# A change to a kernel

A Trainium2 kernel in raw Bass. Each change is traced through the code before it is run; then its result is given, and at the end why.

## The kernel

This version passes the check below. Parts that the changes do not touch are left out, as marked.

~~~python
from contextlib import ExitStack
import concourse.bass as bass
from concourse import mybir
F32 = mybir.dt.float32
U32 = mybir.dt.uint32
I32 = mybir.dt.int32
ALU = mybir.AluOpType
ACT = mybir.ActivationFunctionType
AX = mybir.AxisListType
P = 128
B, L, D = 2, 2048, 128
BLOCKS = B * L // P
PER = BLOCKS // B
H, DK, DV = 4, 16, 32
QK = H * DK
CH = 32
SUB = 16
NC = P // CH
# ... lines 19 to 21 left out
E = 8
EPS = 1e-5
# ... lines 24 to 26 left out
def take(nc, name):
    TAKEN.append(nc.alloc_semaphore(name))
    return TAKEN[-1]
# ... lines 30 to 41 left out
GROUPS = B * PER // 4
# ... lines 43 to 49 left out
def span_of(g):
    at = (g % B) * L + (g // B) * 512
    return slice(at, at + 512)
# ... lines 53 to 69 left out
    to, of = halves(now.rearrange("p (b h) c -> p b h c", b=B)), halves(all_steps)
# ... lines 71 to 74 left out
def stage_project(nc, io, sb):
    with ExitStack() as st:
        def tmp(name, shp):
            return st.enter_context(nc.sbuf_tensor(name, shp, F32))
        def sem(name):
            return take(nc, name)
        def bank(name, shp):
            return st.enter_context(nc.psum_tensor(name, shp, F32))
        x, vk, kq, kqT, gk, gateT, mb, ident = (sb[n] for n in ("r", "vk", "kq", "kqT", "gk", "gateT", "mb", "ident"))
        mask_s, eye, ones_h = sb["mask_s"], sb["eye"], sb["ones_h"]
# ... lines 85 to 88 left out
        sq = own[:, 9 * 256:11 * 256].rearrange("p (n c) -> p n c", n=4)
# ... lines 90 to 99 left out
        wT, b_q, b_k, b_v, b_o, tri, of_j, of_jd, b_qj, S = (sb["l_" + n] for n in (
            "wT", "b_q", "b_k", "b_v", "b_o", "tri", "of_j", "of_jd", "b_qj", "S"))
# ... lines 102 to 107 left out
        x_in, w_in, cw_in = [sem(f"x_in{g}") for g in range(GROUPS)], sem("w_in"), sem("cw_in")
        const, masks = sem("p_const"), sem("p_masks")
        xT_ps, xT_sb, taps, conv_done, h_done = (sem(n) for n in ("xT_ps", "xT_sb", "taps", "conv_done", "h_done"))
        proj, gate_ps, gate_done, squared, tanhed, v_done = (sem(n) for n in ("proj", "gate_ps", "gate_done", "squared", "tanhed", "v_done"))
        sums, guess, root, normed, n_step = (sem(n) for n in ("sums", "guess", "root", "normed", "n_step"))
# ... lines 113 to 119 left out
        with nc.Block() as block:
# ... lines 121 to 158 left out
            def _(pool):
                made = 0
                def keep_where(ap, base, pattern, mult, op=ALU.is_ge, fill=0.0):
                    nonlocal made
                    pool.wait_ge(const, made)
                    pool.affine_select(out=ap, in_=ap, compare_op=op, fill=fill, base=base, pattern=pattern,
                                       channel_multiplier=mult).then_inc(const, 1)
# ... lines 166 to 173 left out
                made = 7
# ... lines 175 to 184 left out
                for ap, base, pattern, mult, at in ((tri2[:, :, :], 0, [[-LC, 2], [0, LC]], 1, 2), (of_head[:, :], 0, [[-DH, NH]], 1, 2),
                                                    (tri2[:, :, :], 0, [[LC, 2], [1, LC]], -1, 3), (of_head[:, :], DH - 1, [[DH, NH]], -1, 4)):
                    pool.wait_ge(l_const, at)
                    pool.affine_select(out=ap, in_=ap, compare_op=ALU.is_ge, fill=0.0, base=base, pattern=pattern,
                                       channel_multiplier=mult).then_inc(l_const, 1)
                pool.memset(S[:, :, 1, 3, 1], 0.0)
                def scale_rows(g):
# ... lines 192 to 194 left out
                    pool.tensor_tensor(gb[:, :, :, :], steps_of(gk, g)[:, :, :, SUB:CH], spread(mb[:, s, :, 1], SUB), ALU.mult).then_inc(a_step, 1)
# ... lines 196 to 200 left out
                for g in range(GROUPS + 2):
# ... lines 202 to 213 left out
                    if 1 <= g <= GROUPS:
                        pool.wait_ge(normed, g)
                        pool.tensor_copy(steps_of(vk, g - 1)[:, :, :, DV:RW], kqn[(g - 1) % 2][:, :, 0, :, 0:DK]).then_inc(k_copied, 1)
# ... lines 217 to 219 left out
            def _(pe):
# ... lines 221 to 269 left out
                pe.wait_ge(w_in, 16 * 5)
# ... lines 271 to 290 left out
            def _(act):
# ... lines 292 to 305 left out
                for g in range(GROUPS + 2):
# ... lines 307 to 314 left out
                    if g < GROUPS:
# ... lines 316 to 318 left out
                        act.activation(sq[:, :, :].rearrange("p (a j) c -> p a j c", a=2), kq_of(g)[:, :, :, 0:QKW], ACT.Square).then_inc(squared, 1)
# ... lines 320 to 324 left out
                        act.activation(th[:, :, :].rearrange("p (a j) h -> p a j h", a=2), kq_of(g)[:, :, :, QKW:QKW + H], ACT.Tanh, scale=0.5).then_inc(tanhed, 1)
                        act.activation(steps_of(vk, g)[:, :, :, 0:DV], psV[:, :, :].rearrange("p n (h c) -> p n h c", h=H), ACT.Copy).then_inc(v_done, 1)
                        act.wait_ge(gate_ps, g + 1)
                        act.activation(gateT[:, span_of(g)], psG[:, :], ACT.Silu).then_inc(gate_done, 1)
# ... lines 329 to 341 left out
            def _(dve):
                def convolve(g):
                    out, b, at = conv[g % 2][:, :], g % B, 512 * (g // B)
# ... lines 345 to 347 left out
                    nc.vector.tensor_scalar(out, xT[:, b, at:at + 512], cw[:, 0:1], None, ALU.mult).then_inc(taps, 1)
# ... lines 349 to 352 left out
                def normalise(g):
                    dve.wait_ge(squared, g + 1)
                    nc.vector.tensor_reduce(n2[:, :], sq[:, :, :].rearrange("p n (h c) -> p (n h) c", c=DK), AX.X, ALU.add).then_inc(sums, 1)
# ... lines 356 to 359 left out
                def scale_kq(g):
                    dve.wait_ge(root, NEWTON * g + NEWTON)
# ... lines 362 to 377 left out
                nc.vector.tensor_reduce(eye[:, :], ident[:, :].rearrange("p (c l) -> p l c", c=NC), AX.X, ALU.add).then_inc(masks, 1)
# ... lines 379 to 409 left out
DH = D // NH
HALF = PER // 2 * P
def half_of(dram, b, u):
    at = b * L + u * HALF
    return dram[at:at + HALF]
# ... lines 415 to 422 left out
def invert_step(eng, m, A, T, prod, step):
# ... lines 424 to 426 left out
    pr = prod[:, 0:H * rows * cols].rearrange("p (h j i) -> p h j i", h=H, j=cols)
    if m:
        eng.wait_ge(step, 2 * m)
# ... lines 430 to 436 stand in the diff
        def sem(name):
            return take(nc, name)
        def bank(name, shp):
            return st.enter_context(nc.psum_tensor(name, shp, F32))
        vk, kq, kqT, gk, mb, tinv, oT = (sb[n] for n in ("vk", "kq", "kqT", "gk", "mb", "tinv", "oT"))
# ... lines 442 to 445 left out
        y0, zz, uw = (tmp(n, [P, B * H * RW + CH]) for n in ("y0", "zz", "uw"))
        on = [tmp(f"on{i}", [P, NC, B, 2 * CH]) for i in range(2)]
        mt, qe = tmp("mt", [P, NC, B, CH]), tmp("qe", [P, B, NC, CH])
        S = tmp("S", [P, NC, B, DV])
        psY = bank("d_psY", [P, 2, 512])
        psC, psS, psO = bank("d_psC", [P, NC, 512]), bank("d_psS", [P, B, DV]), bank("d_psO", [P, B, P])
        vk_in, kq_in, gk_in, y_ps, y_sb, z_ps, z_sb, w_ps, uw_done, c_ps, on_done, qe_done, s_ps, s_sb, o_ps, const = (
# ... lines 453 to 459 stand in the diff
            return slice(c * CH, (c + 1) * CH)
        def key(c):
            return slice(c * CH, c * CH + DK)
# ... lines 463 to 472 left out
        def y_of(bh):
            return slice(nth_of(bh) * RW, (nth_of(bh) + 1) * RW)
        def z_of(bh):
            return slice(HALF_W + nth_of(bh) * RW, HALF_W + (nth_of(bh) + 1) * RW)
        with nc.Block() as block:
            @block.sync
            def _(sp):
                for i in range(2):
                    sp.wait_ge(a_stored[i], 16 * GROUPS // 2)
# ... lines 482 to 484 left out
                for t in range(1, PER):
# ... lines 486 to 489 left out
                    if t == 8:
                        sp.wait_ge(t_stored, 16 * B)
                        for b in range(B):
                            sp.dma_start(tinv[:, b * PER + PER // 2:(b + 1) * PER], half_of(io["t_dram"], b, 1).rearrange("(n p) c -> p n c", p=P)).then_inc(back, 16)
                    if t == 9:
                        sp.dma_start(wo[:, :], io["L0_Wo"][:, :]).then_inc(o_in, 16)
# ... lines 496 to 501 stand in the diff
                    sp.dma_start(vk_now[:, :, :].rearrange("p h c -> p (h c)"), vk[:, t].rearrange("p b h c -> p (b h c)")).then_inc(vk_in, 16)
                    sp.wait_ge(z_ps, t)
                    load_now(sp, gk_now[:, :, :], gk[:, t], gk_in)
                    if t >= 2:
                        sp.wait_ge(c_ps, t - 1)
                        load_now(sp, kq_now[:, :, :], kq[:, t - 1], kq_in)
                sp.wait_ge(c_ps, PER - 1)
                load_now(sp, kq_now[:, :, :], kq[:, PER - 1], kq_in)
# ... lines 510 to 515 stand in the diff
                for t in range(PER):
                    if t == PER // 2:
                        pool.wait_ge(back, 16 * B)
                    for i, used in ((0, y_ps), (1, w_ps)):
                        if t:
                            pool.wait_ge(used, t)
                        for b in range(B):
                            n = t + b * PER
# ... lines 524 to 532 left out
                        pool.wait_ge(t_set, 1 + H)
                    if t == 1:
                        pool.wait_ge(a_in, 16 * B)
                    if 1 <= t < 6:
# ... lines 537 to 548 stand in the diff
                    for bh in IN_TURN:
                        for c in range(NC):
                            mm = nc.tensor.matmul(psY[row(place(c, bh % H)), side(bh), y_of(bh)], tb[i][:, bh // H, bh % H].rearrange("p s i -> p (s i)")[row(c)],
                                                  right(bh)[row(c)], start=True, stop=True)
# ... lines 553 to 560 left out
                def across(t, start):
# ... lines 562 to 565 left out
                    for bh in IN_TURN:
                        for c in range(NC):
                            at = key(place(c, bh % H))
# ... lines 569 to 575 left out
                def per_chunk(t, b):
# ... lines 577 to 579 left out
                    for h in range(H):
                        bh, at = b * H + h, seat(b * H + h)
# ... lines 582 to 585 left out
                    for h in range(H):
                        bh, at = b * H + h, seat(b * H + h)
# ... lines 588 to 591 left out
                    for h in range(H):
                        bh, at = b * H + h, seat(b * H + h)
# ... lines 594 to 599 left out
                def scan(t, c):
                    if c == 0:
                        pe.wait_ge(qe_done, t + 1)
                    else:
                        pe.wait_ge(s_sb, NC * (t + 1) + c + 1)
# ... lines 605 to 612 left out
                    mm.then_inc(o_ps, 1)
# ... lines 614 to 629 left out
                pe.wait_ge(uw_done, PER)
                per_chunk(PER - 1, 0)
                scan(PER - 2, 3)
                per_chunk(PER - 1, 1)
                for c in range(NC):
                    scan(PER - 1, c)
            @block.scalar
            def _(act):
                def collect(t):
                    act.wait_ge(qe_done, t + 1)
                    act.activation(on[t % 2][:, :, :, :], psC[:, :, 0:B * P].rearrange("p c (b l) -> p c b l", b=B)[:, :, :, RW:RW + 2 * CH], ACT.Copy)\
                        .then_inc(on_done, 1)
                for t in range(PER):
                    act.wait_ge(y_ps, t + 1)
                    if t:
                        act.wait_ge(uw_done, t)
                    act.activation(wide(y0), psY[:, :, 0:HALF_W], ACT.Copy).then_inc(y_sb, 1)
                    act.wait_ge(z_ps, t + 1)
# ... lines 648 to 653 stand in the diff
                def state(t, c):
                    dve.wait_ge(s_ps, NC * t + c + NC)
                    if c == 0:
                        dve.wait_ge(on_done, t + 1)
                    dve.wait_ge(o_ps, NC * t + c + 1)
                    nc.vector.tensor_tensor(S[:, (c + 1) % NC], psS[:, :, :], on[t % 2][:, c, :, 0:CH], ALU.add).then_inc(s_sb, 1)
                def outputs(t):
# ... lines 661 to 667 stand in the diff
                    nc.vector.tensor_tensor(mt[:, :, :, 0:DK], eye[:, 0:DK].unsqueeze(1).unsqueeze(1).broadcast_to([P, NC, B, DK]),
                                            c_out[:, :, :, 0:DK], ALU.subtract)
                    q = kqT[:, t:t + PER + 1:PER, 1].rearrange("p b (c l) -> p c b l", c=NC)
# ... lines 671 to 673 left out
                dve.sem_inc(s_sb, NC + 1)
                for t in range(PER + 1):
                    if t >= 2:
                        for c in range(1, NC):
# ... lines 678 to 681 left out
                    if t < PER:
                        dve.wait_ge(w_ps, t + 1)
                        dve.wait_ge(y_sb, t + 1)
                        nc.vector.tensor_tensor(wide(uw), wide(y0), psY[:, :, 0:HALF_W], ALU.subtract).then_inc(uw_done, 1)
                    if t:
                        state(t - 1, 0)
# ... lines 688 to 694 stand in the diff
        def sem(name):
            return take(nc, name)
# ... lines 697 to 713 stand in the diff
            return t[:, span_of(g)]
        o_flat = oT[:, :, :].rearrange("p b l -> p (b l)")
        SETS = [(0, 2), (2, 4), (4, 6), (6, 7), (7, 8)]
        LAST_OF = {hi - 1: i for i, (lo, hi) in enumerate(SETS)}
        with nc.Block() as block:
            @block.sync
            def _(sp):
                sp.dma_start(w["wa"][:, :, :], io["L0_ffn_w1"].rearrange("e d f -> d e f")).then_inc(w_in, 16)
                sp.dma_start(w["wb"][:, :, :], io["L0_ffn_w2"].rearrange("e (f p) d -> p (e f) d", p=P)).then_inc(w_in, 16)
                sp.dma_start(w["b2"][:, :, :], io["L0_ffn_b2"].unsqueeze(0).broadcast_to([P, E, D])).then_inc(w_in, 16)
                for i, name in enumerate(("L1_ffn_W1", "L1_ffn_W3")):
                    f = io[name].shape[2]
                    sp.dma_start(v["wac"][:, :, i * f:(i + 1) * f], io[name].rearrange("e d f -> d e f")).then_inc(v_in, 16)
# ... lines 727 to 754 stand in the diff
                    act.activation(sd[:, lo:hi], ve[:, lo:hi], ACT.Sqrt).then_inc(rooted, 1)
                def normalise(g):
                    act.wait_ge(stat_done, [i for i, (lo, hi) in enumerate(SETS) if lo <= g < hi][0] + 1)
                    for k in range(4):
                        n = blocks_of(g).start + k
                        ins = act.activation(x[:, n], r[:, n], ACT.Identity, scale=rstd[:, g, k:k + 1], bias=shift[:, g, k:k + 1])
                    ins.then_inc(n_done, 1)
                def copy(g):
                    act.wait_ge(t_ps, g + 1)
# ... lines 764 to 777 stand in the diff
                        normalise(g - 4)
                    if g >= 5:
# ... lines 780 to 790 stand in the diff
                        pe.wait_ge(r_done, g - 1)
                    for k in range(4):
                        mm = nc.tensor.matmul(psO[g % 2][:, k * P:(k + 1) * P], channels(gateT, g)[:, k * P:(k + 1) * P], wn[:, :], start=True, stop=True)
                    mm.then_inc(o_ps, 1)
# ... lines 795 to 800 left out
                    mm.then_inc(t_ps, 1)
                def choose(g):
                    pe.wait_ge(t_sb, g + 1)
# ... lines 804 to 817 stand in the diff
                        turn(g - 3)
# ... lines 819 to 827 stand in the diff
                    nc.vector.tensor_tensor(r[:, s], r[:, s], psO[g % 2][:, :].rearrange("p (k d) -> p k d", k=4), ALU.add).then_inc(r_done, 1)
                def tally(g):
                    dve.wait_ge(r_done, g + 1)
# ... lines 831 to 833 left out
                def spread_of(i):
# ... lines 835 to 843 left out
                    nc.vector.tensor_scalar(m2[:, lo:hi], m2[:, lo:hi], 1.0 / D, EPS, ALU.mult, ALU.add).then_inc(s_step, 1)
# ... lines 845 to 847 left out
                def finish(i):
# ... lines 849 to 851 left out
                    nc.vector.reciprocal(rstd[:, lo:hi], sd[:, lo:hi]).then_inc(s_step, 1)
                    dve.wait_ge(s_step, hi + steps + 1)
                    nc.vector.scalar_tensor_tensor(shift[:, lo:hi], mean[:, lo:hi], -0.5, rstd[:, lo:hi], ALU.mult, ALU.mult).then_inc(stat_done, 1)
# ... lines 855 to 865 stand in the diff
                        finish(LAST_OF[g])
                dve.wait_ge(l_ps, GROUPS)
                nc.vector.tensor_copy(logits[:, :, :].rearrange("p (b n) e -> p b n e", b=B), psL[:, :, :, :])
# ... lines 869 to 874 left out
def newton_dve(dve, y, t, x, done, base):
    for i in range(0, 9, 3):
        if i:
            dve.wait_ge(done, base + i)
        dve.tensor_tensor(t, y, y, ALU.mult).then_inc(done, 1)
        dve.wait_ge(done, base + i + 1)
        dve.scalar_tensor_tensor(t, t, -0.5, x, ALU.mult, ALU.mult).then_inc(done, 1)
        dve.wait_ge(done, base + i + 2)
        dve.scalar_tensor_tensor(y, t, 1.5, y, ALU.add, ALU.mult).then_inc(done, 1)
    dve.wait_ge(done, base + 9)
TILES = (B * L + E * (P - 1)) // P
def stage_single(nc, io, sb, tag, w_in, wa, wb, b2):
    F = io["L0_ffn_w1"].shape[2]
    NF = F // P
    PACK = 8
    WORDS = -(-TILES // PACK)
    ROWS, LEAD, DEEP, WDEEP, LAG = 8, 4, 3, 4, 9
    CUT = 8
    with ExitStack() as st:
        def tmp(name, shp, dt=F32):
            return st.enter_context(nc.sbuf_tensor(f"{tag}_{name}", shp, dt))
        def sem(name):
            return take(nc, f"{tag}_{name}")
        def bank(name, shp):
            return st.enter_context(nc.psum_tensor(f"{tag}_{name}", shp, F32))
# ... lines 900 to 903 left out
        before, ones = tmp("before", [P, P], F16), tmp("ones", [P, P], F16)
# ... lines 905 to 907 left out
        count, ends, first, one = (tmp(n, [P, E]) for n in ("count", "ends", "first", "one"))
# ... lines 909 to 916 left out
        row = [tmp(f"row{i}", [P, XW]) for i in range(ROWS)]
# ... lines 918 to 923 left out
        power, ve, rs = tmp("power", [P, 1]), tmp("ve", [P, TILES]), tmp("rs", [P, TILES])
# ... lines 925 to 927 left out
        const, step, exped, weighed, selected, counted, upto_done, placed, split, hot, hot_col, found, decoded, numbered, packed, read, stored = (sem(n) for n in (
            "const", "step", "exped", "weighed", "selected", "counted", "upto_done", "placed", "split", "hot", "hot_col", "found", "decoded", "numbered", "packed",
            "read", "stored"))
        b1_in, b1_ps, b1_done, y_done, var, spread_of, rooted = (sem(n) for n in ("b1_in", "b1_ps", "b1_done", "y_done", "var", "spread_of", "rooted"))
        up_in = [sem(f"up_in{i}") for i in range(WDEEP)]
        row_in = [sem(f"row_in{i}") for i in range(ROWS)]
        x_ps, x_sb, h_ps, h_done, y_ps, z_done, n_done, sent = (sem(n) for n in (
# ... lines 935 to 938 left out
        def expert(eng, g):
            at = eng.value_load(words[0:1, g // PACK:g // PACK + 1], min_val=0, max_val=2 ** 24 - 1) if g % PACK == 0 else expert.word[eng]
# ... lines 941 to 945 left out
        with nc.Block() as block:
            @block.sync
            def _(sp):
# ... lines 949 to 952 left out
                sp.wait_ge(w_in, 16 * 3)
# ... lines 954 to 967 left out
            def _(pool):
# ... lines 969 to 981 left out
                pool.affine_select(out=before[:, :], in_=before[:, :], compare_op=ALU.is_ge, fill=0.0, base=-1, pattern=[[1, P]],
                                   channel_multiplier=-1)
                pool.affine_select(out=tri[:, :], in_=tri[:, :], compare_op=ALU.is_ge, fill=0.0, base=-1, pattern=[[1, BLOCKS + 1]],
                                   channel_multiplier=-1).then_inc(const, 1)
                for j in range(PACK):
                    pool.wait_ge(const, 2 + j)
                    pool.affine_select(out=pack[:, :], in_=pack[:, :], compare_op=ALU.not_equal, fill=float(E ** j), base=-j,
                                       pattern=[[-PACK, WORDS]], channel_multiplier=1).then_inc(const, 1)
# ... lines 990 to 1004 left out
                def root(g):
                    pool.wait_ge(var, g + 1)
                    pool.tensor_scalar(ve[:, g:g + 1], mv[:, g, 1:2], EPS, None, ALU.add).then_inc(spread_of, 1)
                    pool.wait_ge(spread_of, g + 1)
                    pool.tensor_tensor(rs[:, g:g + 1], ve[:, g:g + 1], power[:, :], ALU.pow).then_inc(rooted, 1)
# ... lines 1010 to 1017 left out
            def _(pe):
# ... lines 1019 to 1059 left out
                pe.wait_ge(w_in, 16 * 3)
# ... lines 1061 to 1072 left out
            def _(act):
# ... lines 1074 to 1082 left out
                def gelu(g):
# ... lines 1084 to 1087 left out
                    for f in range(NF):
                        act.activation(hT[g % DEEP][:, f], psH[g % 3][:, f], ACT.Gelu, bias=b1[:, bass.ds(who * NF + f, 1)]).then_inc(h_done, 1)
# ... lines 1090 to 1098 left out
            def _(dve):
# ... lines 1100 to 1115 left out
                v.reciprocal(xe[:, :, D], den[:, :]).then_inc(weighed, 1)
# ... lines 1117 to 1166 left out
def stage_attend(nc, io, sb, router, br_in):
    C, R = LC, 4
    NJ = NH // R
    UNITS = 2 * R
    G = GROUPS
    with ExitStack() as st:
        def tmp(name, shp):
            return st.enter_context(nc.sbuf_tensor(f"l_{name}", shp, F32))
        def sem(name):
            return take(nc, f"l_{name}")
        def bank(name, shp):
            return st.enter_context(nc.psum_tensor(f"l_{name}", shp, F32))
        xe, ident, slot, logits = sb["xe"], sb["ident"], sb["slot"], sb["logits"]
        wT, b_q, b_k, b_v, b_o, tri, of_j, of_jd, b_qj, vw, S = (sb["l_" + n] for n in (
            "wT", "b_q", "b_k", "b_v", "b_o", "tri", "of_j", "of_jd", "b_qj", "vw", "S"))
        xT, xs, z, oT = tmp("xT", [D, 4, P]), tmp("xs", [D, 4, P]), tmp("z", [P, 4, D]), tmp("oT", [D, 4, 2, C])
# ... lines 1183 to 1197 left out
        a_ps, a_sb, d_ps, d_sb, s_sb, q_half, o_ps, o_sb, y_ps, z_done, stat, var, rooted, inv, shifted, xn_done, t_ps, t_sb, l_ps, l_sb = (sem(n) for n in (
# ... lines 1199 to 1204 left out
        def state_of(g, c):
            at = g // B % 2
# ... lines 1207 to 1213 left out
        with nc.Block() as block:
# ... lines 1215 to 1235 left out
            def _(pe):
# ... lines 1237 to 1287 left out
                def attend(g, k):
# ... lines 1289 to 1298 left out
                    for j in range(NJ):
                        for r in range(R):
                            for ch in range(2):
                                at = 4 * DH * (1 + NJ * r + j) - DH * j
# ... lines 1303 to 1389 left out
                def root(g):
                    act.wait_ge(var, g + 1)
                    act.activation(sd[:, :], ve[:, :], ACT.Sqrt).then_inc(rooted, 1)
# ... lines 1393 to 1492 left out
def stage_chain(nc, io, sb, tag, v_in, br_in, wac, wb):
# ... lines 1494 to 1503 left out
    with ExitStack() as st:
        def tmp(name, shp, dt=F32):
            return st.enter_context(nc.sbuf_tensor(f"{tag}_{name}", shp, dt))
        def sem(name):
            return take(nc, f"{tag}_{name}")
        def sems(name, n=2):
            return [sem(f"{name}{i}") for i in range(n)]
        def bank(name, shp):
            return st.enter_context(nc.psum_tensor(f"{tag}_{name}", shp, F32))
# ... lines 1513 to 1523 left out
        before, ones = tmp("before", [P, P], F16), tmp("ones", [P, P], F16)
        tri = tmp("tri", [BLOCKS, BLOCKS + 1])
        upto = tmp("upto", [BLOCKS, BLOCKS + 1, PAIRS], F16)
        n_of, ends, first, one, here = (tmp(n, [P, PAIRS]) for n in ("n_of", "ends", "first", "one", "here"))
# ... lines 1528 to 1537 left out
        row = flat_row[:, 0:BLOCKS * XW].rearrange("p (t c) -> p t c", c=XW)
# ... lines 1539 to 1542 left out
        power, ve, rs, shift = tmp("power", [P, 1]), *(tmp(n, [P, BLOCKS]) for n in ("ve", "rs", "shift"))
# ... lines 1544 to 1571 left out
        with nc.Block() as block:
# ... lines 1573 to 1588 left out
            def _(pool):
                pool.iota(rank[:, :], pattern=[[-1, E]], base=E, channel_multiplier=0, allow_small_or_imprecise_dtypes=True)
                at = 0
                pool.memset(holds[:, :, :], 0.0).then_inc(const, 1)
                for a in range(E - 1):
                    n, base = E - 1 - a, E * (E - a)
                    pool.iota(pair_no[:, at:at + n], pattern=[[1 if a % 2 else -1, n]], base=base + 1 if a % 2 else base + n,
                              channel_multiplier=0, allow_small_or_imprecise_dtypes=True)
# ... lines 1597 to 1611 left out
                pool.affine_select(out=before[:, :], in_=before[:, :], compare_op=ALU.is_ge, fill=0.0, base=-1, pattern=[[1, P]],
                                   channel_multiplier=-1)
                pool.affine_select(out=tri[:, :], in_=tri[:, :], compare_op=ALU.is_ge, fill=0.0, base=-1, pattern=[[1, BLOCKS + 1]],
                                   channel_multiplier=-1).then_inc(const, 1)
                held, at = holds[:, :, :].rearrange("p e q -> p (e q)"), 0
# ... lines 1617 to 1643 left out
                def root(t):
                    pool.wait_ge(var, t + 1)
                    pool.tensor_scalar(ve[:, t:t + 1], mv[:, t, 1:2], EPS, None, ALU.add).then_inc(rooted, 1)
                    pool.wait_ge(rooted, 2 * t + 1)
                    pool.tensor_tensor(rs[:, t:t + 1], ve[:, t:t + 1], power[:, :], ALU.pow).then_inc(rooted, 1)
                    pool.wait_ge(rooted, 2 * t + 2)
                    pool.tensor_scalar(shift[:, t:t + 1], mv[:, t, 0:1], rs[:, t:t + 1], -1.0, ALU.mult, ALU.mult).then_inc(shifted, 1)
# ... lines 1651 to 1656 left out
                at = 0
# ... lines 1658 to 1667 left out
            def _(pe):
# ... lines 1669 to 1716 left out
                pe.wait_ge(v_in, 16 * 3)
# ... lines 1718 to 1730 left out
            def _(act):
# ... lines 1732 to 1734 left out
                def gate(i):
                    act.wait_ge(h_ps, i + 1)
                    if i >= 2:
                        act.wait_ge(h_done, i - 1)
                    act.activation(pre[i % 2][:, :, :], psH[i % 3][:, 0:NF], ACT.Silu).then_inc(silu, 1)
                def normalise(t):
                    act.wait_ge(shifted, t + 1)
                    act.activation(row[:, t, 0:D], row[:, t, 0:D], ACT.Identity, scale=rs[:, t:t + 1], bias=shift[:, t:t + 1]).then_inc(n_done, 1)
# ... lines 1743 to 1755 left out
            def _(dve):
# ... lines 1757 to 1787 left out
                v.reciprocal(rcp[:, :], den[:, :]).then_inc(recip, 1)
# ... lines 1789 to 1831 left out
                def add(i, at, t):
# ... lines 1833 to 1836 left out
                    v.scalar_tensor_tensor(z, psY[i % 3][:, 0:D], flat_row[:, bass.ds(t * XW + at + D, 1)], z, ALU.mult, ALU.add).then_inc(z_done, 1)
# ... lines 1838 to 1841 left out
                dve.wait_ge(v_in, 16 * 3)
# ... lines 1843 to 1856 left out
def build(nc, io):
# ... lines 1858 to 1860 left out
    with ExitStack() as ctx:
        def keep(name, shp):
            return ctx.enter_context(nc.sbuf_tensor(name, shp, F32))
        sb = {"ident": keep("ident", [P, P]), "r": keep("r", [P, BLOCKS, D])}
        io["outs0"] = nc.dram_tensor("outs0_dram", [TILES * P, D], F32, kind="Internal").ap()
        io["xe_dram"] = nc.dram_tensor("xe_dram", [B * L, XW], F32, kind="Internal").ap()
        sb["spare"], sb["ones_h"] = keep("spare", [P, 2 * B * L]), keep("ones_h", [P, H])
        for n, shp in (("wT", [D, 4, D]), ("b_q", [D, 1]), ("b_k", [D, 1]), ("b_v", [P, D]), ("b_o", [P, D]), ("tri", [P, LC]), ("of_j", [P, 4]),
# ... lines 1869 to 1876 stand in the diff
                return steps.enter_context(nc.sbuf_tensor(name, shp, F32))
            sb["vk"], sb["kq"], sb["gk"] = step("vk", [P, PER, B, H, RW]), step("kq", [P, PER, B, H, RW]), step("gk", [P, PER, B, H, CH])
            sb["kqT"], sb["mb"] = step("kqT", [P, BLOCKS, 2, P]), step("mb", [P, BLOCKS, H, 2])
            sb["mask_s"], sb["eye"] = step("mask_s", [P, 2]), step("eye", [P, CH])
# ... lines 1881 to 1888 stand in the diff
        sb["xe"], sb["logits"] = keep("xe", [P, BLOCKS, XW]), keep("logits", [P, BLOCKS, E])
# ... lines 1890 to 1896 stand in the diff
            stage_single(nc, io, sb, "e0", w_in, **w)
            give_back(nc, (v_in,))
            br_in = take(nc, "br_in")
            stage_attend(nc, io, sb, router[1], br_in)
        give_back(nc, (v_in, br_in))
        stage_chain(nc, io, sb, "e1", v_in, br_in, **v)
# ... lines 1903 to 1907 left out
    arrays, io = {}, {}
# ... lines 1909 to 1912 left out
        io[short] = nc.dram_tensor(f"in_{name}", a.shape, mybir.dt.from_np(a.dtype), kind="ExternalInput").ap()
# ... lines 1914 to 1917 left out
~~~

## The check

Each version is built for the chip and then run in the instruction-level simulator with its race detector on. The run must end, and the outputs must be finite and agree with the reference within bounds. A version can fail by a data race, a semaphore race, a deadlock, NaN or inf, wrong values, a read of memory that it has not written, or a refusal by the build. The simulator fills memory that was never written with NaN and refuses most reads of bytes that still belong to an earlier tile.

## Change 1, to the kernel above

~~~diff
--- before.py
+++ after.py
@@ -430,7 +430,9 @@
     eng.tensor_tensor(pr, a_view[:, :, m:m + 1, m + 1:].broadcast_to(shape), t_view[:, :, 0:cols, m:m + 1].broadcast_to(shape), ALU.mult).then_inc(step, 1)
     eng.wait_ge(step, 2 * m + 1)
     eng.tensor_tensor(t_view[:, :, 0:cols, m + 1:], t_view[:, :, 0:cols, m + 1:], pr, ALU.subtract).then_inc(step, 1)
-def stage_delta(nc, io, sb, a_stored, first_back, router, router_in, o_in):
+SQUARE_AT = (7, 8, 11, 12, 15)
+GATES_AHEAD = B * ((PER - 2 - 6) // 4 + 1)
+def stage_delta(nc, io, sb, a_stored, first_back, router, router_in, o_in, gated, squared):
     with ExitStack() as st:
         def tmp(name, shp):
             return st.enter_context(nc.sbuf_tensor(name, shp, F32))
@@ -453,7 +455,9 @@
             sem(n) for n in ("vk_in", "kq_in", "gk_in", "y_ps", "y_sb", "z_ps", "z_sb", "w_ps", "uw_done", "c_ps", "on_done",
                              "qe_done", "s_ps", "s_sb", "o_ps", "d_const"))
         passed, ones_set = sem("passed"), sem("ones_set")
-        wo, nw, ones_b, eps = (sb[n] for n in ("wo", "nw", "ones_b", "eps"))
+        wo, nw, pick, lift, eps, ones_h, gateT = (sb[n] for n in ("wo", "nw", "pick", "lift", "eps", "ones_h", "gateT"))
+        o_flat, warm = oT[:, :, :].rearrange("p b l -> p (b l)"), tmp("warm", [P, 1])
+        out_done, lift_in = sem("out_done"), sem("lift_in")
         a_in, t_set, i_step, t_stored, back = (sem(n) for n in ("j_a_in", "j_t_set", "j_step", "j_t_stored", "j_back"))
         expanded = [sem(f"expanded{i}") for i in range(2)]
         def row(c):
@@ -496,6 +500,9 @@
                         for h in range(H):
                             sp.dma_start(nw[h * DV:(h + 1) * DV, :], io["L0_norm_w"].rearrange("(n a) -> n a", a=1)).then_inc(o_in, 16)
                     if t == 10:
+                        sp.wait_ge(ones_set, 6)
+                        for k in range(1, NC):
+                            sp.dma_start(lift[k * CH:(k + 1) * CH], lift[0:CH]).then_inc(lift_in, 16)
                         for to, name in zip(router, ("L0_ffn_gate_w", "L1_ffn_Wr")):
                             sp.dma_start(to[:, :], io[name][:, :]).then_inc(router_in, 16)
                     sp.wait_ge(y_ps, t)
@@ -510,6 +517,7 @@
                 sp.wait_ge(kq_in, 48 * PER)
                 sp.wait_ge(o_in, 16 * (H + 1))
                 sp.wait_ge(router_in, 32)
+                sp.wait_ge(lift_in, 16 * (NC - 1))
             @block.gpsimd
             def _(pool):
                 pool.wait_ge(first_back, 16 * B)
@@ -537,12 +545,21 @@
                         for m in range(3 * t - 3, 3 * t):
                             invert_step(pool, m, A, T, prod, i_step)
                     if t == 7:
-                        pool.memset(eps[:, :], EPS)
-                        pool.memset(ones_b[:, :], 0.0).then_inc(ones_set, 1)
-                        pool.wait_ge(ones_set, 1)
-                        for h in range(H):
-                            pool.memset(ones_b[h * DV:(h + 1) * DV, h * DV:(h + 1) * DV], 1.0 / DV).then_inc(ones_set, 1)
-                        pool.wait_ge(ones_set, 1 + H)
+                        pool.memset(eps[:, :], EPS).then_inc(ones_set, 1)
+                        pool.memset(pick[:, :], 0.0).then_inc(ones_set, 1)
+                        pool.memset(lift[:, :, :], 1.0).then_inc(ones_set, 1)
+                        pool.wait_ge(ones_set, 3)
+                        pool.tensor_copy(pick[:, 7 * H:8 * H], ones_h[:, :]).then_inc(ones_set, 1)
+                        pool.affine_select(out=lift[0:CH], in_=lift[0:CH], compare_op=ALU.is_ge, fill=0.0, base=0,
+                                           pattern=[[P, 2], [1, P]], channel_multiplier=-DV).then_inc(ones_set, 1)
+                        pool.wait_ge(ones_set, 5)
+                        pool.affine_select(out=lift[0:CH], in_=lift[0:CH], compare_op=ALU.is_ge, fill=0.0, base=DV - 1,
+                                           pattern=[[-P, 2], [-1, P]], channel_multiplier=DV).then_inc(ones_set, 1)
+                        pool.wait_ge(ones_set, 6)
+                    if t % 4 == 2 and t >= 6:
+                        pool.wait_ge(out_done, t - 2)
+                        for g in range(B * (t - 6) // 4, B * (t - 6) // 4 + B):
+                            pool.tensor_tensor(gateT[:, span_of(g)], o_flat[:, span_of(g)], gateT[:, span_of(g)], ALU.mult).then_inc(gated, 1)
             @block.tensor
             def _(pe):
                 def apply(i, right, done):
@@ -648,6 +665,13 @@
                     act.activation(wide(zz), psY[:, :, HALF_W:2 * HALF_W], ACT.Copy, scale=mask_s[:, 1:2]).then_inc(z_sb, 1)
                     if t:
                         collect(t - 1)
+                    if t == 9:
+                        act.wait_ge(ones_set, 6)
+                        act.activation(warm[:, :], eps[:, :], ACT.Sqrt)
+                    if t in SQUARE_AT:
+                        g = SQUARE_AT.index(t)
+                        act.wait_ge(gated, g + 1)
+                        act.activation(o_flat[:, span_of(g)], o_flat[:, span_of(g)], ACT.Square).then_inc(squared, 1)
                 collect(PER - 1)
             @block.vector
             def _(dve):
@@ -661,7 +685,7 @@
                     dve.wait_ge(o_ps, NC * t + 2 * NC - 1)
                     nc.vector.tensor_tensor(oT[:, :, t * P:(t + 1) * P].rearrange("p b (c l) -> p b c l", c=NC),
                                             psO[:, :, :].rearrange("p b (c l) -> p b c l", c=NC),
-                                            on[t % 2][:, :, :, CH:2 * CH].rearrange("p c b l -> p b c l"), ALU.add)
+                                            on[t % 2][:, :, :, CH:2 * CH].rearrange("p c b l -> p b c l"), ALU.add).then_inc(out_done, 1)
                 def turns(t):
                     dve.wait_ge(c_ps, t + 1)
                     c_out = psC[:, :, 0:B * P].rearrange("p c (b l) -> p c b l", b=B)
@@ -688,7 +712,7 @@
                 for c in range(1, NC):
                     state(PER - 1, c)
                 outputs(PER - 1)
-def stage_close_delta(nc, io, sb, w, v, router, w_in, v_in, router_in, o_in):
+def stage_close_delta(nc, io, sb, w, v, router, w_in, v_in, gated, squared):
     with ExitStack() as st:
         def tmp(name, shp):
             return st.enter_context(nc.sbuf_tensor(name, shp, F32))
@@ -697,17 +721,16 @@
         def bank(name, shp):
             return st.enter_context(nc.psum_tensor(name, shp, F32))
         oT, gateT, r, ident, x = (sb[n] for n in ("oT", "gateT", "r", "ident", "x"))
-        wo, nw, ones_b, eps, logits = (sb[n] for n in ("wo", "nw", "ones_b", "eps", "logits"))
+        wo, nw, pick, lift, eps, logits = (sb[n] for n in ("wo", "nw", "pick", "lift", "eps", "logits"))
         wn = tmp("c_wn", [H * DV, D])
-        sq, xs = ([tmp(f"c_{n}{i}", [P, 512]) for i in range(2)] for n in ("sq", "xs"))
-        rs = [tmp(f"c_rs{i}", [P, 512]) for i in range(3)]
+        xs = [tmp(f"c_xs{i}", [P, 512]) for i in range(2)]
+        rs = tmp("c_rs", [P, GROUPS // 2, P])
         stats = tmp("c_stats", [P, GROUPS, 4, 6])
         mean, gap, m2, ve, sd, rstd, shift = (tmp(f"c_{n}", [P, GROUPS, 4]) for n in ("mean", "gap", "m2", "ve", "sd", "rstd", "shift"))
-        warm = tmp("c_warm", [P, 1])
         psB, psO, psT = ([bank(f"c_ps{n}{i}", [P, 512]) for i in range(2)] for n in ("B", "O", "T"))
-        psL = bank("c_psL", [P, B, PER, E])
-        squared, gated, b_ps, b_root, b_inv, scaled, o_ps, r_done, wn_done = (sem(f"c_{n}") for n in (
-            "squared", "gated", "b_ps", "b_root", "b_inv", "scaled", "o_ps", "r_done", "wn_done"))
+        psL, psM = bank("c_psL", [P, B, PER, E]), bank("c_psM", [P, GROUPS // 2, P])
+        m_ps, m_root, m_inv, b_ps, scaled, o_ps, r_done, wn_done = (sem(f"c_{n}") for n in (
+            "m_ps", "m_root", "m_inv", "b_ps", "scaled", "o_ps", "r_done", "wn_done"))
         s_step, ve_done, rooted, stat_done, n_done, t_ps, t_sb, l_ps = (sem(f"c_{n}") for n in (
             "s_step", "ve_done", "rooted", "stat_done", "n_done", "t_ps", "t_sb", "l_ps"))
         def channels(t, g):
@@ -727,28 +750,16 @@
                 sp.dma_start(v["wb"][:, :, :], io["L1_ffn_W2"].rearrange("e (f p) d -> p (e f) d", p=P)).then_inc(v_in, 16)
             @block.gpsimd
             def _(pool):
-                def gate(g):
+                for g in range(GATES_AHEAD, GROUPS):
                     pool.tensor_tensor(channels(gateT, g), channels(o_flat, g), channels(gateT, g), ALU.mult).then_inc(gated, 1)
-                def scale(g):
-                    pool.wait_ge(gated, g + 1)
-                    pool.wait_ge(b_inv, g + 1)
-                    pool.tensor_tensor(channels(gateT, g), channels(gateT, g), rs[g % 3][:, :], ALU.mult).then_inc(scaled, 1)
-                gate(0)
-                for g in range(GROUPS):
-                    if g + 1 < GROUPS:
-                        gate(g + 1)
-                    scale(g)
             @block.scalar
             def _(act):
                 def square(g):
-                    if g >= 2:
-                        act.wait_ge(b_ps, g - 1)
-                    act.activation(sq[g % 2][:, :], channels(o_flat, g), ACT.Square).then_inc(squared, 1)
-                def root(g):
-                    act.wait_ge(b_ps, g + 1)
-                    if g >= 3:
-                        act.wait_ge(scaled, g - 2)
-                    act.activation(rs[g % 3][:, :], psB[g % 2][:, :], ACT.Sqrt, bias=eps[:, 0:1]).then_inc(b_root, 1)
+                    act.wait_ge(gated, g + 1)
+                    act.activation(channels(o_flat, g), channels(o_flat, g), ACT.Square).then_inc(squared, 1)
+                def root(i):
+                    act.wait_ge(m_ps, i + 1)
+                    act.activation(rs[:, i], psM[:, i], ACT.Sqrt, bias=eps[:, 0:1]).then_inc(m_root, 1)
                 def deviation(i):
                     lo, hi = SETS[i]
                     act.wait_ge(ve_done, i + 1)
@@ -764,14 +775,14 @@
                     if g >= 2:
                         act.wait_ge(l_ps, g - 1)
                     act.activation(xs[g % 2][:, :], psT[g % 2][:, :], ACT.Copy).then_inc(t_sb, 1)
-                act.activation(warm[:, :], eps[:, :], ACT.Sqrt)
-                square(0)
-                square(1)
+                square(5)
+                root(0)
+                square(6)
+                square(7)
+                root(1)
                 for g in range(GROUPS + 5):
-                    if g < GROUPS:
-                        root(g)
-                        if g + 2 < GROUPS:
-                            square(g + 2)
+                    if g in (1, 3):
+                        root(2 + g // 2)
                     if g >= 3 and g - 3 in LAST_OF:
                         deviation(LAST_OF[g - 3])
                     if 4 <= g < GROUPS + 4:
@@ -780,11 +791,23 @@
                         copy(g - 5)
             @block.tensor
             def _(pe):
-                def squares(g):
-                    pe.wait_ge(squared, g + 1)
+                def means(i):
+                    pe.wait_ge(squared, 2 * i + 2)
+                    if i:
+                        pe.wait_ge(m_root, i)
+                    for j in range(2):
+                        for k in range(4):
+                            mm = nc.tensor.matmul(psM[k * CH:(k + 1) * CH, i], pick[:, (7 - j) * H:(7 - j) * H + CH],
+                                                  channels(o_flat, 2 * i + j)[:, k * P:(k + 1) * P], start=j == 0, stop=j == 1)
+                    mm.then_inc(m_ps, 1)
+                def spread_rows(g):
+                    pe.wait_ge(m_inv, g // 2 + 1)
                     if g >= 2:
-                        pe.wait_ge(b_root, g - 1)
-                    nc.tensor.matmul(psB[g % 2][:, :], ones_b[:, :], sq[g % 2][:, :], start=True, stop=True).then_inc(b_ps, 1)
+                        pe.wait_ge(scaled, g - 1)
+                    for k in range(4):
+                        at = slice(k * CH, (k + 1) * CH)
+                        mm = nc.tensor.matmul(psB[g % 2][:, k * P:(k + 1) * P], lift[at, g % 2], rs[at, g // 2], start=True, stop=True)
+                    mm.then_inc(b_ps, 1)
                 def output(g):
                     pe.wait_ge(scaled, g + 1)
                     if g >= 2:
@@ -804,14 +827,18 @@
                     for k in range(4):
                         mm = nc.tensor.matmul(psL[:, g % B, 4 * (g // B) + k], xs[g % 2][:, k * P:(k + 1) * P], router[0][:, :], start=True, stop=True)
                     mm.then_inc(l_ps, 1)
-                squares(0)
-                squares(1)
+                means(0)
+                means(1)
+                spread_rows(0)
+                spread_rows(1)
                 pe.wait_ge(wn_done, 1)
                 for g in range(GROUPS + 4):
+                    if g in (0, 2):
+                        means(2 + g // 2)
                     if g < GROUPS:
                         output(g)
                     if g + 2 < GROUPS:
-                        squares(g + 2)
+                        spread_rows(g + 2)
                     if g >= 4:
                         choose(g - 4)
                     if 3 <= g < GROUPS + 3:
@@ -819,9 +846,13 @@
             @block.vector
             def _(dve):
                 steps = 0
-                def inverse(g):
-                    dve.wait_ge(b_root, g + 1)
-                    nc.vector.reciprocal(rs[g % 3][:, :], rs[g % 3][:, :]).then_inc(b_inv, 1)
+                def inverse(i):
+                    dve.wait_ge(m_root, i + 1)
+                    nc.vector.reciprocal(rs[:, i], rs[:, i]).then_inc(m_inv, 1)
+                def scale(g):
+                    dve.wait_ge(gated, g + 1)
+                    dve.wait_ge(b_ps, g + 1)
+                    nc.vector.tensor_tensor(channels(gateT, g), channels(gateT, g), psB[g % 2][:, :], ALU.mult).then_inc(scaled, 1)
                 def residual(g):
                     s = blocks_of(g)
                     dve.wait_ge(o_ps, g + 1)
@@ -855,11 +886,15 @@
                     steps += 1
                 nc.vector.tensor_scalar(wn[:, :], wo[:, :], nw[:, 0:1], None, ALU.mult).then_inc(wn_done, 1)
                 inverse(0)
+                scale(0)
                 inverse(1)
+                scale(1)
                 for g in range(GROUPS):
+                    if g in (0, 2):
+                        inverse(2 + g // 2)
                     residual(g)
                     if g + 2 < GROUPS:
-                        inverse(g + 2)
+                        scale(g + 2)
                     tally(g)
                     if g in LAST_OF:
                         spread_of(LAST_OF[g])
@@ -1869,8 +1904,9 @@
                        ("of_jd", [P, 4 * DH]), ("b_qj", [P, 4]), ("S", [P, B, 2, 4, 2, 4 * DH])):
             sb["l_" + n] = keep("l_" + n, shp)
         sb["oT"], sb["gateT"] = sb["spare"][:, 0:B * L].rearrange("p (b l) -> p b l", b=B), sb["spare"][:, B * L:2 * B * L]
-        for n, shp in (("wo", [H * DV, D]), ("nw", [P, 1]), ("ones_b", [P, P]), ("eps", [P, 1])):
+        for n, shp in (("wo", [H * DV, D]), ("nw", [P, 1]), ("pick", [P, CH + 7 * H]), ("eps", [P, 1])):
             sb[n] = keep(n, shp)
+        sb["lift"] = sb["l_S"][:, 0, 0].rearrange("p c d e -> p (c d e)").rearrange("p (j c) -> p j c", j=2)
         router = [keep(f"router{i}", [D, E]) for i in range(2)]
         with ExitStack() as steps:
             def step(name, shp):
@@ -1881,8 +1917,8 @@
             sb["tinv"] = step("tinv", [P, BLOCKS, H * SUB])
             sb["vk_now"], sb["kq_now"], sb["gk_now"] = step("vk_now", [P, B * H, RW]), step("kq_now", [P, B * H, RW]), step("gk_now", [P, B * H, CH])
             made = stage_project(nc, io, sb)
-            router_in, o_in = take(nc, "router_in"), take(nc, "o_in")
-            stage_delta(nc, io, sb, *made, router, router_in, o_in)
+            router_in, o_in, gated, squared = (take(nc, n) for n in ("router_in", "o_in", "o_gated", "o_squared"))
+            stage_delta(nc, io, sb, *made, router, router_in, o_in, gated, squared)
         F0, F1 = io["L0_ffn_w1"].shape[2], io["L1_ffn_W1"].shape[2]
         w = {"wa": keep("wa", [D, E, F0]), "wb": keep("wb", [P, E * (F0 // P), D]), "b2": keep("b2", [P, E, D])}
         v = {"wac": keep("wac", [D, E, 2 * F1]), "wb": keep("vb", [P, E * (F1 // P), D])}
@@ -1890,7 +1926,7 @@
         sb["x"], sb["br1"] = sb["xe"][:, :, 0:D], keep("br1", [P, E])
         sb["slot"] = ctx.enter_context(nc.sbuf_tensor("slot", [P, BLOCKS], U32))
         w_in, v_in = (take(nc, n) for n in ("m_w_in", "m_v_in"))
-        stage_close_delta(nc, io, sb, w, v, router, w_in, v_in, router_in, o_in)
+        stage_close_delta(nc, io, sb, w, v, router, w_in, v_in, gated, squared)
         give_back(nc, (w_in, v_in))
         with ExitStack() as att:
             sb["l_vw"] = [att.enter_context(nc.sbuf_tensor(f"l_vw{i}", [P, 4, NH + 1, 4 * DH], F32)) for i in range(2)]
~~~

### Trace

**Step 1. The diff, hunk by hunk.**
- Constants `SQUARE_AT` and `GATES_AHEAD`; `stage_delta` takes the semaphores `gated` and `squared`.
- Delta setup: names `pick`, `lift`, `ones_h`, `gateT`, a flat view of `oT`, a `warm` tile, semaphores `out_done` and `lift_in`.
- Sync: three copies of `lift[0:CH]` to the other quadrants at t=10, with a final wait.
- Pool: builds `pick` and `lift` at t=7; gates at t=6, 10, 14.
- Scalar: a warm Sqrt at t=9 and in-place squares at `SQUARE_AT`.
- Vector: `outputs` increments `out_done`.
- Close stage: `rs` becomes one tile, `psM` is added, pool does only the last gates, scalar takes roots from `psM`, PE gets `means` and `spread_rows`, vector gets `scale`.
- Build: `pick` replaces `ones_b`, `lift` is a view of `l_S`, semaphores are passed through.

**Step 2. The early gates.** With PER=16 and B=2, `GATES_AHEAD` = 2*(8//4+1) = 6. At t=6, g runs over 0,1; at t=10 over 2,3; at t=14 over 4,5. The wait `out_done >= t-2` gives 4, 8, 12. `outputs(0..3)` fill columns 0..511 of both batches, which is exactly `span_of(0)` and `span_of(1)`; the next pairs follow in the same way. Could pool stall the recurrence? Its wait comes after the expansions of its own t, and asks for `outputs(t-3)`, which belongs to an earlier turn of vector. No cycle shows in the printed lines.

**Step 3. The squares in delta.** Scalar at t=7 waits `gated >= 1`, set by pool at t=6; t=8 needs 2; t=11 and 12 need 3 and 4 (pool t=10); t=15 needs 5 (pool t=14). Pool's read of `o_flat` is finished before the square overwrites it, and pool itself waited for vector's write. Later `outputs` write other columns. The in-place update is ordered.

**Step 4. `pick` and `lift`.** Pool's three memsets raise `ones_set` to 3, the copy and first select to 5, the second select to 6, with waits between dependent steps. Is `lift` the right size? `[:, 0, 0]` leaves 4*2*4*DH elements. `NJ = NH // R` with `of_j` four wide points to NH=16 and DH=8, so 256 elements, or [P, 2, 128]. The memset `S[:, :, 1, 3, 1]` is a different slice. The selects keep j*128+c between 32p and 32p+31, so rows 0..3 serve j=0 and rows 4..7 serve j=1, and rows 8..31 are zero. Sync waits for 6 before copying, and `lift_in` 48 is awaited before the block ends.

**Step 5. `means`.** `pick` has 60 columns, with `ones_h` in 28..31. For j=0 the slice 28:60 puts the heads in output rows 0..3; for j=1 the slice 24:56 puts them in rows 4..7. Both name the rows that `lift` expects. The value in `ones_h` is set in lines left out, so whether it carries 1/DV cannot be seen.

**Step 6. Accumulation in `psM`.** For each k, the j=0 matmul has `start=True` and the j=1 matmul adds. Does a `start` of another k clear the bits? Output k lies in its own quadrant, and the Trainium skill's PSUM page says the clearing covers the bank on the written quadrants only. The four groups are independent. Old columns keep their data when `means(i+1)` starts. All 32 rows of each quadrant are written, so `rs` is finite, with sqrt(eps) in idle rows.

**Step 7. `psM` between engines.** `means(i)` waits `m_root >= i`, so scalar's read of the bank is finished before the next writes; `root(i)` waits `m_ps >= i+1`. No clash between engines. The banks number 2+2+2+1+1 = 8 when each tensor has whole banks, which fits.

**Step 8. The order in the close stage.** `means(0)` needs squares 0,1; `means(1)` needs four and `root(0)`; `means(2)` needs six, and `square(5)` is scalar's first instruction; `means(3)` needs eight and `root(2)`. `spread_rows(0)` needs `m_inv` 1, `scale(0)` needs `b_ps` 1, then `inverse(1)` and `scale(1)`. In the loop, vector's g=0 does `inverse(2)` on `m_root` 3, from scalar's g=1, which needs only PE's `means(2)`. `deviation(0)` sits at scalar's g=4, behind `root(3)`; that needs `means(3)` at PE g=2, reached after `spread_rows(3)`, which asks for `scaled` 2 and `m_inv` 2, both supplied before vector's loop. At g=5, `scale(7)` needs `spread_rows(7)`, which precedes `choose` and `turn` on PE. No deadlock appears.

**Step 9. `scale` and the last gates.** Vector reads one operand from PSUM and one from SBUF, which is legal, and waits for both `gated` and `b_ps`. `spread_rows(g)` waits `scaled >= g-1`, so `psB[g % 2]` has been drained of g-2. Pool's gates 6,7 and scalar's `square(6)`, `square(7)` are tied by `gated`. These are closed.

**Step 10. `spread_rows` within one bank.** The lines are `at = slice(k * CH, (k + 1) * CH)` and `matmul(psB[g % 2][:, k * P:(k + 1) * P], lift[at, g % 2], rs[at, g // 2], start=True, stop=True)`. For g=0: k=0 contracts partitions 0..31 and writes columns 0..127; k=1 contracts 32..63 and writes columns 128..255; k=2 and k=3 follow. Each output covers all 128 partitions of the same 2 KiB bank.

Is queue order enough here? The start partition of the operands picks the row tile, so these are row tiles 0, 32, 64, 96. The skill's TensorE page says matmuls on distinct row tiles run concurrently, about 4 ns apart, while each streams 128 columns, more than 50 ns. The PSUM page says TensorE writes from different row tiles of one tiling mode into one bank and quadrant collide, even at different columns, with error 1004 from four fp32 columns upward. No wait stands between the four matmuls; only the last increments `b_ps`. Disjoint columns do not help.

By contrast, `apply` sends chunk c to quadrant `place(c, bh % H)`, and `psC` holds one bank per chunk. `means` contracts all 128 partitions, so it has one row tile and is clean.

**Step 11. Weighing.** Gating, squares, accumulation and the close-stage schedule all close. The value of `ones_h` is unseen and would be a finite error, found only at the end. The four row tiles sharing one bank in `spread_rows(0)` is the fault met first, on every schedule where PE overlaps row tiles. The doubt left is whether the race detector models collisions inside TensorE. The forecast is a PSUM bank conflict in `psB`.

Verdict before the run: it fails with a data race (chance of passing: 40 in 100).

### Result

The version failed with a data race.

~~~text
PsumBankConflict: PSUM bank conflict (core 0): PE WRITE(c_psB0) and the earlier PE WRITE(c_psB0) both use PSUM bank 0, partitions 0-31, and nothing orders them: the earlier instruction is PE instruction #4845 and engine PE is only synchronized with PE instructions through #4836. PSUM collision: two Tensor Engine matmuls from different row tiles (stationary operands at SBUF partitions 0 and 32, tiling mode 32x128) write the same PSUM bank quadrant (partitions 0-127 and 0-127) without ordering. The PE array runs different row tiles of one tiling mode concurrently; on trn2 this is NRT error 1004 (PSUM_COLLISION) at 4 or more fp32 columns per matmul and silently wrong sums at 1-2 columns.
Prior Instruction I-3375 :  PE Matmult wait:S[c_m_inv]>=1 out=[dt.float32@c_psB0_set:[[512, 128], [1, 128]]] in=[dt.float32@c_rs_set:[[512, 32], [1, 128]], dt.float32@l_S_set:[[1024, 32], [1, 128]]] start_tensor_calc=True stop_tensor_calc=True tile_size=(32, 128) tile_position=(0, 0) 
Current Instruction I-3376 :  PE Matmult out=[dt.float32@c_psB0_set+128:[[512, 128], [1, 128]]] in=[dt.float32@c_rs_set+16384:[[512, 32], [1, 128]], dt.float32@l_S_set+32768:[[1024, 32], [1, 128]]] start_tensor_calc=True stop_tensor_calc=True tile_size=(32, 128) tile_position=(32, 0) 
~~~

## Trying a fix

Step 10 found this fault: I-3375 and I-3376 are `spread_rows(0)` at k=0 and k=1, row tiles 0 and 32, writing `c_psB0` at columns 0 and 128. A repair must make each matmul wait for its predecessor's completion; separate banks are unavailable, as all eight are named.

~~~diff
--- before.py
+++ after.py
@@ -807,6 +807,6 @@
                     for k in range(4):
                         at = slice(k * CH, (k + 1) * CH)
-                        mm = nc.tensor.matmul(psB[g % 2][:, k * P:(k + 1) * P], lift[at, g % 2], rs[at, g // 2], start=True, stop=True)
-                    mm.then_inc(b_ps, 1)
+                        pe.wait_ge(b_ps, 4 * g + k)
+                        nc.tensor.matmul(psB[g % 2][:, k * P:(k + 1) * P], lift[at, g % 2], rs[at, g // 2], start=True, stop=True).then_inc(b_ps, 1)
                 def output(g):
                     pe.wait_ge(scaled, g + 1)
@@ -852,5 +852,5 @@
                 def scale(g):
                     dve.wait_ge(gated, g + 1)
-                    dve.wait_ge(b_ps, g + 1)
+                    dve.wait_ge(b_ps, 4 * g + 4)
                     nc.vector.tensor_tensor(channels(gateT, g), channels(gateT, g), psB[g % 2][:, :], ALU.mult).then_inc(scaled, 1)
                 def residual(g):
~~~

Every row tile now starts only after the previous increment of `b_ps`, so no two write `psB` together. The count rises by four per group, and `scale(g)` asks for 4 * g + 4; PE waits only on its own earlier matmuls, so no cycle arises. Increments are ordered one after another. The remaining risk is a fault hidden behind this one, chiefly the unseen value in `ones_h`, which would give finite wrong outputs. Chance of passing: 82 in 100.

The patched version passed the check.

The run confirms the patch and the count of 4 * g + 4 on `b_ps`; the patched version was not run on a chip. It cures the fault and gives up the row tiles' overlap. The wait at k=0 orders more than `psB` needs, since consecutive groups use different banks. "A repair must make each matmul wait" is too strong: one row tile contracting all 128 partitions, with a separate copy of `lift` for each k that is zero outside partitions 32k to 32k+31, would need no wait between the four matmuls.

## Why change 1 failed

The rule is in the Trainium skill's PSUM page: TensorE writes from different row tiles of one tiling mode into one bank and quadrant must be ordered by software; queue order does not do that. Before the change, `squares` contracted all partitions through `ones_b[:, :]`, which is one row tile.

The collision is a fault on the chip too: the page measured error 1004 at four or more fp32 columns, and each matmul here has 128. This kernel was not run on a chip.

The trace in hindsight. The forecast of the trace was right, and step 10 decided it. The result settles the doubt in step 11 about whether the checker models collisions inside TensorE; it does.

Step 4 inferred NH=16 and DH=8 because the definition of NH is not printed; the printed `l_S` row of 1024 elements equals 2\*2\*4\*2\*4\*DH and confirms DH=8.

Step 5 left the value in `ones_h` open. The patched version keeps the same `pick` copy and passed, so that value serves. Step 10's contrast with `apply` and `psC` rests partly on left-out lines, `place` and `per_chunk` among them. The patch leaves the gating and squaring of steps 2 and 3 as they were.

To carry over. When a matmul is split by slicing its contraction at partitions 32k, check whether the pieces write the same PSUM bank and quadrant. Disjoint columns and queue order do not separate different row tiles of one tiling mode.
